# A change to a kernel

A Trainium2 kernel in Tile for eight cores. Each change is traced through the code before it is run; then its result is given, and at the end why.

## The inputs

From the reference program:

~~~python
kernel_name = 'mk_xattn_ffn_d1_seqx_r8_5b2e82'
~~~

The reference program's inputs, by name, type and shape, before any split over the cores:

~~~text
x: bfloat16 [16, 128, 128]
ctx_1024: bfloat16 [16, 128, 128]
L0_xattn_Wq: bfloat16 [128, 128]
L0_xattn_bq: bfloat16 [128]
L0_xattn_Wk: bfloat16 [128, 128]
L0_xattn_bk: bfloat16 [128]
L0_xattn_Wv: bfloat16 [128, 128]
L0_xattn_bv: bfloat16 [128]
L0_xattn_Wo: bfloat16 [128, 128]
L0_xattn_bo: bfloat16 [128]
L0_ffn_w1: bfloat16 [4, 128, 512]
L0_ffn_b1: bfloat16 [4, 512]
L0_ffn_w2: bfloat16 [4, 512, 128]
L0_ffn_b2: bfloat16 [4, 128]
L0_ffn_wr: bfloat16 [128, 4]
L0_ffn_br: bfloat16 [4]
~~~

## The kernel

This version passes the check below.

~~~python
import numpy as np
import concourse.bass as bass
import concourse.tile as tile
from concourse import mybir
BF = mybir.dt.bfloat16
F32 = mybir.dt.float32
ALU = mybir.AluOpType
ACT = mybir.ActivationFunctionType
AX = mybir.AxisListType
ET = mybir.EngineType
R8 = float(1.0 / np.sqrt(8.0))
EPS = 1e-5
CSH = 0.25
def input_shard_spec():
    sh = (("core_a", "core_b", "hbm"), None, None)
    return {"x": sh, "ctx_1024": sh}
def _bc(ap, axis, n):
    a = ap.unsqueeze(axis)
    shape = list(a.shape)
    shape[axis] = n
    return a.broadcast_to(shape)
def kernel(tc, ins, outs):
    nc = tc.nc
    out = outs[0]
    g = lambda n: ins[n]
    with (
        tc.sbuf_pool(name="sb", bufs=1) as sb,
        tc.psum_pool(name="ps", bufs=2) as ps,
    ):
        with tc.manual_schedule(engines={ET.Activation, ET.DVE, ET.PE, ET.SP, ET.Pool}):
            o_sb = body(tc, nc, g, sb, ps)
        every = [sb.tile([128, 8, 128], BF, name=f"every{b}") for b in range(2)]
        with tc.collective(replica_groups=[list(range(8))], shared_outs=[e[:] for e in every], sems=2) as cc:
            incs = [cc.remote_dma_broadcast_einops(every[b][:], o_sb[b][:], remote_sem=cc.sems[b], repeat="R p f -> S p R f") for b in range(2)]
            for b in range(2):
                cc.wait_inc(cc.sems[b], incs[b], acquire=[every[b][:]])
        for b in range(2):
            nc.sync.dma_start(out=out[:, :, :].rearrange("(r b) s d -> b s r d", b=2)[b], in_=every[b][:])
def body(tc, nc, g, sb, ps):
    V, S, PE, GP = nc.vector, nc.scalar, nc.tensor, nc.gpsimd
    def T(shape, name, dt=BF):
        return sb.tile(shape, dt, name=name)
    def P(tag, name, dt=F32):
        return ps.tile([128, 512 if dt == F32 else 1024], dt, name=name, tag=tag)
    def mm(o, l, r, start=False, stop=True):
        PE.matmul(o, l, r, start=start, stop=stop, skip_group_check=True)
    x_sb, c_sb = T([128, 2, 128], "x_sb"), T([128, 2, 128], "c_sb")
    wq, wk, wv, wo = (T([128, 128], n) for n in ("wq", "wk", "wv", "wo"))
    w1, w2 = T([128, 4, 512], "w1"), T([128, 16, 128], "w2")
    wr = T([128, 4], "wr")
    bqk = T([128, 2], "bqk")
    b1p, b2p, rowp = T([128, 512], "b1p"), T([128, 128], "b2p"), T([128, 264], "rowp")
    bvp, bop, brp = rowp[:, 0:128], rowp[:, 128:256], rowp[:, 256:260]
    D = nc.sync.dma_start
    D(out=wq[:], in_=g("L0_xattn_Wq")[:, :])
    S.dma_start(out=c_sb[:], in_=g("ctx_1024")[:, :, :].rearrange("b s d -> s b d"))
    D(out=x_sb[:], in_=g("x")[:, :, :].rearrange("b s d -> s b d"))
    S.dma_start(out=wk[:], in_=g("L0_xattn_Wk")[:, :])
    D(out=bqk[:, 1:2], in_=g("L0_xattn_bk")[:].unsqueeze(1))
    D(out=bqk[:, 0:1], in_=g("L0_xattn_bq")[:].unsqueeze(1))
    S.preload_act_table_set("natural_log_exp_and_others")
    sh = T([128, 160], "sh")
    ident = sh[:, 15:143]
    blk = T([128, 16], "blk")
    msk = T([128, 16, 32], "msk")
    kte, kto = T([128, 2, 144], "kte"), T([128, 2, 144], "kto")
    row0 = T([128, 128], "row0")
    ee = T([128, 4, 128], "ee")
    gbp = T([128, 16, 128], "gbp")
    nmk = T([128, 4, 4, 4], "nmk")
    one, on4, cen = T([128, 128], "one"), T([128, 128], "on4"), T([128, 128], "cen")
    lg = T([128, 2, 8], "lg", F32)
    mhalf, eps, ve = T([128, 1], "mhalf", F32), T([128, 1], "eps", F32), T([128, 2], "ve", F32)
    V.memset(sh[:], 0.0)
    V.memset(blk[:], 1.0)
    V.memset(msk[:], 0.0)
    V.memset(ee[:], 0.0)
    V.memset(eps[:], EPS)
    V.memset(kte[:], 0.0)
    V.memset(kto[:], 0.0)
    V.memset(rowp[:], 0.0)
    V.memset(row0[:], 0.0)
    V.memset(row0[0:1, :], 1.0)
    GP.affine_select(out=sh[:], in_=sh[:], pattern=[[-1, 160]], compare_op=ALU.not_equal, fill=1.0, base=15, channel_multiplier=1)
    GP.affine_select(out=blk[:], in_=blk[:], pattern=[[-8, 16]], compare_op=ALU.is_ge, fill=0.0, base=0, channel_multiplier=1)
    GP.affine_select(out=blk[:], in_=blk[:], pattern=[[8, 16]], compare_op=ALU.is_ge, fill=0.0, base=7, channel_multiplier=-1)
    GP.affine_select(out=msk[:], in_=msk[:], pattern=[[-1, 16], [0, 32]], compare_op=ALU.is_ge, fill=-1.0e30, base=0, channel_multiplier=1)
    blkq = T([128, 16], "blkq")
    GP.tensor_scalar(out=blkq[:], in0=blk[:], scalar1=bqk[:, 0:1], scalar2=R8, op0=ALU.mult, op1=ALU.mult)
    GP.memset(b1p[:], 0.0)
    GP.affine_select(out=ee[:], in_=ee[:], pattern=[[-1, 4], [0, 128]], compare_op=ALU.not_equal, fill=1.0 / (128 * CSH), base=0, channel_multiplier=1)
    GP.tensor_scalar(out=cen[:], in0=ident, scalar1=-1.0 / 128, scalar2=None, op0=ALU.add)
    GP.memset(mhalf[:], -0.5)
    GP.memset(on4[:], -CSH)
    GP.memset(one[:], 1.0)
    GP.memset(lg[:], -1.0e30)
    GP.memset(b2p[:], 0.0)
    GP.memset(nmk[:], 1.0)
    GP.affine_select(out=nmk[:], in_=nmk[:], pattern=[[1, 4], [0, 4], [-1, 4]], compare_op=ALU.not_equal, fill=0.0, base=0, channel_multiplier=0)
    GP.memset(gbp[:], 0.0)
    D(out=w1[:], in_=g("L0_ffn_w1")[:, :, :].rearrange("e d h -> d e h"))
    D(out=wv[:], in_=g("L0_xattn_Wv")[:, :])
    D(out=bvp[0:1, :], in_=g("L0_xattn_bv")[:].unsqueeze(0))
    D(out=b1p[0:4, :], in_=g("L0_ffn_b1")[:, :])
    D(out=wo[:], in_=g("L0_xattn_Wo")[:, :])
    D(out=bop[0:1, :], in_=g("L0_xattn_bo")[:].unsqueeze(0))
    D(out=w2[:], in_=g("L0_ffn_w2")[:, :, :].rearrange("e (j h) d -> h (e j) d", j=4))
    D(out=wr[:], in_=g("L0_ffn_wr")[:, :])
    D(out=brp[0:1, :], in_=g("L0_ffn_br")[:].unsqueeze(0))
    D(out=b2p[0:4, :], in_=g("L0_ffn_b2")[:, :])
    ws = T([128, 1], "ws", F32)
    wqc = T([128, 128], "wqc")
    V.tensor_reduce(out=ws[:], in_=wq[:], axis=AX.X, op=ALU.add)
    V.scalar_tensor_tensor(out=wqc[:], in0=ws[:].broadcast_to([128, 128]), scalar=-1.0 / 128, in1=wq[:], op0=ALU.mult, op1=ALU.add)
    cT, xT = T([128, 2, 128], "cT"), T([128, 2, 128], "xT")
    wkT, wvT, wqT, woT = (T([128, 128], n) for n in ("wkT", "wvT", "wqT", "woT"))
    st1 = T([128, 2, 6], "st1", F32)
    mv1 = T([128, 2, 2], "mv1", F32)
    ln1 = T([128, 2], "ln1", F32)
    std1, rst1 = T([128, 2], "std1", F32), T([128, 2], "rst1", F32)
    wq_p = P("tr", "wq_p", BF)
    PE.transpose(wq_p[:, 0:128], wqc[:], ident)
    S.copy(wqT[:], wq_p[:, 0:128])
    cT_p = P("tr", "cT_p", BF)
    for b in range(2):
        PE.transpose(cT_p[:, b * 128:(b + 1) * 128], c_sb[:, b, :], ident)
    V.tensor_copy(cT[:].rearrange("p b s -> p (b s)"), cT_p[:, 0:256])
    xT_p = P("o", "xT_p", BF)
    for b in range(2):
        PE.transpose(xT_p[:, b * 128:(b + 1) * 128], x_sb[:, b, :], ident)
    V.tensor_copy(xT[:].rearrange("p b s -> p (b s)"), xT_p[:, 0:256])
    wk_p = P("h", "wk_p", BF)
    PE.transpose(wk_p[:, 0:128], wk[:], ident)
    S.copy(wkT[:], wk_p[:, 0:128])
    q_p, k_p = [P("s", "q_p0"), P("o", "q_p1")], [P("h", "k_p0"), P("s", "k_p1")]
    qT = T([128, 2, 128], "qT")
    mm(q_p[0][:, 0:128], wqT[:], xT[:, 0, :], start=True)
    mm(k_p[0][:, 0:128], wkT[:], cT[:, 0, :], start=True)
    mm(q_p[1][:, 0:128], wqT[:], xT[:, 1, :], start=True)
    mm(k_p[1][:, 0:128], wkT[:], cT[:, 1, :], start=True)
    for b in range(2):
        V.bn_stats(out=st1[:, b, :], in_=x_sb[:, b, :])
    for b in range(2):
        V.bn_aggr(out=mv1[:, b, :], in_=st1[:, b, :])
    V.tensor_scalar(out=qT[:, 0, :], in0=q_p[0][:, 0:128], scalar1=R8, scalar2=None, op0=ALU.mult)
    V.tensor_scalar(out=kte[:, 0, 15:143], in0=k_p[0][:, 0:128], scalar1=bqk[:, 1:2], scalar2=None, op0=ALU.add)
    S.activation(kto[:, 0, 14:142], k_p[0][:, 0:128], ACT.Identity, bias=bqk[:, 1:2])
    S.activation(kte[:, 1, 15:143], k_p[1][:, 0:128], ACT.Identity, bias=bqk[:, 1:2])
    S.mul(qT[:, 1, :], q_p[1][:, 0:128], R8)
    S.activation(kto[:, 1, 14:142], k_p[1][:, 0:128], ACT.Identity, bias=bqk[:, 1:2])
    S.activation(ln1[:], mv1[:, :, 1], ACT.Ln, bias=eps[:])
    S.activation(std1[:], ln1[:], ACT.Exp, scale=0.5)
    S.activation(rst1[:], ln1[:], ACT.Exp, scale=-0.5)
    pr = [T([128, 16, 128], f"pr{b}") for b in range(2)]
    sc = [None, None]
    def qk_mul(b, r, u0, n):
        base = (kte, kto)[r][:, b, 2 * u0:2 * u0 + 128]
        src = bass.AP(tensor=base.tensor, offset=base.offset, ap=[base.ap[0], [2, n], [1, 128]])
        o = pr[b][:].rearrange("p (u r) s -> p r u s", r=2)[:, r, u0:u0 + n, :]
        V.tensor_tensor(out=o, in0=_bc(qT[:, b, :], 1, n), in1=src, op=ALU.mult)
    def qk_mm(b, r, u0, n):
        if sc[b] is None:
            sc[b] = P("s", f"sc{b}")
        for u in range(u0, u0 + n):
            w = 2 * u + r
            mm(sc[b][:, w * 16:w * 16 + 16], pr[b][:, w, :], blk[:], start=(w == 0), stop=False)
    dg = T([128, 2, 128], "dg")
    kb = T([128, 32], "kb")
    kbw = T([128, 2, 256], "kbw")
    v = T([128, 2, 128], "v")
    w1c = T([128, 4, 512], "w1c")
    def w1_mm(e):
        t = P("h", f"w1_p{e}")
        mm(t[:], cen[:], w1[:, e, :], start=True, stop=False)
        mm(t[:], ee[:, e, :], b1p[:])
        return t
    def w1_ev(e, t):
        S.copy(w1c[:, e, :], t[:])
    qk_mul(0, 0, 0, 8)
    qk_mul(0, 1, 0, 4)
    qk_mul(0, 1, 4, 4)
    V.tensor_scalar(out=dg[:, 0, :], in0=ident, scalar1=std1[:, 0:1], scalar2=None, op0=ALU.mult)
    qk_mul(1, 0, 0, 8)
    kb_p = P("tr", "kb_p")
    for b in range(2):
        mm(kb_p[:, b * 16:(b + 1) * 16], kte[:, b, 15:143], blkq[:], start=True)
    S.copy(kb[:], kb_p[:, 0:32])
    kbw_p = P("h", "kbw_p")
    mm(kbw_p[:], ident, msk[:].rearrange("p w c -> p (w c)"), start=True, stop=False)
    qk_mm(0, 0, 0, 8)
    for w in range(16):
        mm(kbw_p[:, w * 32:(w + 1) * 32], sh[:, w:w + 128], kb[:], stop=(w == 15))
    S.copy(kbw[:].rearrange("p b (w h) -> p w b h", h=16), kbw_p[:].rearrange("p (w b h) -> p w b h", b=2, h=16))
    qk_mm(0, 1, 0, 4)
    wv_p = P("tr", "wv_p", BF)
    PE.transpose(wv_p[:, 0:128], wv[:], ident)
    S.copy(wvT[:].rearrange("p (d h) -> p h d", d=8), wv_p[:, 0:128].rearrange("p (h d) -> p h d", d=8))
    t0 = w1_mm(0)
    qk_mm(0, 1, 4, 4)
    mm(sc[0][:, 0:256], dg[:, 0, :], kbw[:, 0, :], stop=False)
    v_p = P("tr", "v_p")
    for b in range(2):
        mm(v_p[:, b * 128:(b + 1) * 128], row0[:], bvp.rearrange("o (h d) -> o d h", d=8), start=True, stop=False)
        mm(v_p[:, b * 128:(b + 1) * 128], cT[:, b, :], wvT[:])
    S.copy(v[:].rearrange("p b c -> p (b c)"), v_p[:, 0:256])
    t1 = w1_mm(1)
    qk_mm(1, 0, 0, 8)
    nm = T([128, 2, 16], "nm")
    a = [T([128, 16, 16], f"a{b}") for b in range(2)]
    ash = [T([128, 16, 16], f"ash{b}") for b in range(2)]
    def maxes(b):
        V.tensor_reduce(out=nm[:, b, :], in_=sc[b][:, 0:256].rearrange("p (w h) -> p h w", w=16), axis=AX.X, op=ALU.max, negate=True)
        mm(sc[b][:, 0:256], ident, _bc(nm[:, b, :], 1, 16))
        S.activation(a[b][:].rearrange("p w h -> p (w h)"), sc[b][:, 0:256], ACT.Exp, scale=rst1[:, b:b + 1])
    def shifts(b):
        for h in range(2):
            ap_ = P("tr", f"ash_p{b}{h}")
            for w in range(8 * h, 8 * h + 8):
                c = (w - 8 * h) * 16
                mm(ap_[:, c:c + 16], sh[:, 30 - w:158 - w], a[b][:, w, :], start=(c == 0), stop=(c == 112))
            S.copy(ash[b][:, 8 * h:8 * h + 8, :].rearrange("p w h -> p (w h)"), ap_[:, 0:128])
    sm_p = [None, None]
    def sums(b):
        sm_p[b] = P("tr", f"sm{b}")
        for w in range(16):
            mm(sm_p[b][:, 0:16], ident, a[b][:, w, :], start=(w == 0), stop=(w == 15))
    maxes(0)
    w1_ev(0, t0)
    qk_mul(1, 1, 0, 4)
    qk_mm(1, 1, 0, 4)
    qk_mul(1, 1, 4, 4)
    V.tensor_scalar(out=dg[:, 1, :], in0=ident, scalar1=std1[:, 1:2], scalar2=None, op0=ALU.mult)
    qk_mm(1, 1, 4, 4)
    mm(sc[1][:, 0:256], dg[:, 1, :], kbw[:, 1, :], stop=False)
    shifts(0)
    maxes(1)
    w1_ev(1, t1)
    pv = [T([128, 16, 128], f"pv{b}") for b in range(2)]
    o_p = [None, None]
    def av(b, w0, n):
        if o_p[b] is None:
            o_p[b] = P("o", f"o_p{b}")
        V.tensor_tensor(
            out=pv[b][:, w0:w0 + n, :].rearrange("p w (d h) -> p w d h", h=16),
            in0=_bc(v[:, b, :].rearrange("p (d h) -> p d h", h=16), 1, n),
            in1=_bc(ash[b][:, w0:w0 + n, :], 2, 8), op=ALU.mult)
    def av_mm(b, w0, n):
        for w in range(w0, w0 + n):
            mm(o_p[b][:, 0:128], sh[:, w:w + 128], pv[b][:, w, :], start=(w == 0), stop=(w == 15))
    rc = T([128, 2, 16], "rc", F32)
    on = T([128, 2, 128], "on")
    oT = T([128, 2, 128], "oT")
    x2_p = [None, None]
    st2, mv2, rst2 = T([128, 2, 6], "st2", F32), T([128, 2, 2], "mv2", F32), T([128, 2], "rst2", F32)
    x2 = T([128, 2, 128], "x2", F32)
    xn2, xT2 = T([128, 2, 128], "xn2"), T([128, 2, 128], "xT2")
    def norm(b):
        V.reciprocal(rc[:, b, :], sm_p[b][:, 0:16])
        V.tensor_tensor(
            out=on[:, b, :].rearrange("p (h d) -> p d h", h=16),
            in0=o_p[b][:, 0:128].rearrange("p (d h) -> p d h", h=16),
            in1=_bc(rc[:, b, :], 1, 8), op=ALU.mult)
    def o_tr(b):
        t = P("tr", f"oT_p{b}", BF)
        PE.transpose(t[:, 0:128], on[:, b, :], ident)
        V.tensor_copy(oT[:, b, :], t[:, 0:128])
    def x2_seed(b):
        x2_p[b] = P("s", f"x2_p{b}")
        mm(x2_p[b][:, 0:128], ident, x_sb[:, b, :], start=True, stop=False)
        mm(x2_p[b][:, 0:128], row0[:], bop, stop=False)
    def ln2_stats(b):
        V.bn_stats(out=st2[:, b, :], in_=x2_p[b][:, 0:128])
        V.bn_aggr(out=mv2[:, b, :], in_=st2[:, b, :])
        V.tensor_scalar(out=ve[:, b:b + 1], in0=mv2[:, b, 1:2], scalar1=EPS, scalar2=None, op0=ALU.add)
        GP.tensor_tensor(out=rst2[:, b:b + 1], in0=ve[:, b:b + 1], in1=mhalf[:], op=ALU.pow)
    def ln2_norm(b):
        V.tensor_scalar(out=xn2[:, b, :], in0=x2_p[b][:, 0:128], scalar1=mv2[:, b, 0:1], scalar2=rst2[:, b:b + 1], op0=ALU.subtract, op1=ALU.mult)
    def ln2_tr(b):
        t = P("tr", f"xT2_p{b}", BF)
        PE.transpose(t[:, 0:128], xn2[:, b, :], ident)
        V.tensor_scalar(out=xT2[:, b, :], in0=t[:, 0:128], scalar1=CSH, scalar2=None, op0=ALU.add)
    gb = T([128, 4, 4], "gb")
    b1T = T([128, 4, 4], "b1T")
    rrow = T([128, 128], "rrow")
    top, hs = T([128, 2, 8], "top", F32), T([128, 2], "hs", F32)
    th, gt = T([128, 2, 4], "th", F32), T([128, 2, 4], "gt", F32)
    def router_mm(b):
        l_p = P("tr", f"l_p{b}")
        mm(l_p[:, 0:4], row0[:], brp, start=True, stop=False)
        mm(l_p[:, 0:4], on4[:], wr[:], stop=False)
        mm(l_p[:, 0:4], xT2[:, b, :], wr[:])
        return l_p
    def router(b, l_p):
        V.tensor_copy(lg[:, b, 0:4], l_p[:, 0:4])
        V.max(out=top[:, b, :], in_=lg[:, b, :])
        V.tensor_scalar(out=hs[:, b:b + 1], in0=top[:, b, 0:1], scalar1=top[:, b, 1:2], scalar2=-0.5, op0=ALU.add, op1=ALU.mult)
    def gates(b):
        S.activation(th[:, b, :], lg[:, b, 0:4], ACT.Tanh, bias=hs[:, b:b + 1])
        V.tensor_scalar(out=th[:, b, :], in0=th[:, b, :], scalar1=1.0, scalar2=0.5, op0=ALU.add, op1=ALU.mult)
        V.scalar_tensor_tensor(out=gt[:, b, :], in0=lg[:, b, 0:4], scalar=top[:, b, 1:2], in1=th[:, b, :], op0=ALU.is_ge, op1=ALU.mult)
    y_p = [None, None]
    hT = [[T([128, 512], f"hT{b}{e}") for e in range(4)] for b in range(2)]
    acc = T([128, 2, 128], "acc", F32)
    o_sb = [T([128, 128], f"o_sb{b}") for b in range(2)]
    def hw1(b, e):
        h_p = P("h", f"h{b}{e}")
        for j in range(4):
            mm(h_p[:, j * 128:(j + 1) * 128], w1c[:, e, j * 128:(j + 1) * 128], xT2[:, b, :], start=(j == 0), stop=(j == 3))
        S.activation(hT[b][e][:], h_p[:], ACT.Gelu)
    def yw2(b, e):
        if y_p[b] is None:
            y_p[b] = P("o", f"y_p{b}")
        for j in range(4):
            mm(y_p[b][:, e * 128:(e + 1) * 128], hT[b][e][:, j * 128:(j + 1) * 128], w2[:, e * 4 + j, :], start=(e == 0 and j == 0), stop=False)
        mm(y_p[b][:, e * 128:(e + 1) * 128], ee[:, e, :], rrow[:], stop=True)
    def combine(b, e):
        V.scalar_tensor_tensor(
            out=o_sb[b][:] if e == 3 else acc[:, b, :], in0=y_p[b][:, e * 128:(e + 1) * 128], scalar=gt[:, b, e:e + 1],
            in1=x2[:, b, :] if e == 0 else acc[:, b, :], op0=ALU.mult, op1=ALU.add)
    av(0, 0, 8)
    av(0, 8, 8)
    wo_p = P("h", "wo_p", BF)
    PE.transpose(wo_p[:, 0:128], wo[:], ident)
    sums(0)
    x2_seed(0)
    shifts(1)
    S.preload_act_table(ACT.Gelu)
    S.copy(woT[:], wo_p[:, 0:128])
    av_mm(0, 0, 8)
    av_mm(0, 8, 8)
    av(1, 0, 8)
    sums(1)
    x2_seed(1)
    t2 = w1_mm(2)
    w1_ev(2, t2)
    norm(0)
    av_mm(1, 0, 8)
    o_tr(0)
    av(1, 8, 4)
    mm(x2_p[0][:, 0:128], oT[:, 0, :], woT[:])
    av_mm(1, 8, 4)
    av(1, 12, 4)
    ln2_stats(0)
    av_mm(1, 12, 4)
    S.copy(x2[:, 0, :], x2_p[0][:, 0:128])
    t3 = w1_mm(3)
    w1_ev(3, t3)
    ln2_norm(0)
    norm(1)
    ln2_tr(0)
    o_tr(1)
    hw1(0, 0)
    mm(x2_p[1][:, 0:128], oT[:, 1, :], woT[:])
    S.copy(x2[:, 1, :], x2_p[1][:, 0:128])
    ln2_stats(1)
    hw1(0, 1)
    l0 = router_mm(0)
    b1T_p = P("tr", "b1T_p", BF)
    for j in range(4):
        PE.transpose(b1T_p[:, j * 128:(j + 1) * 128], b1p[:, j * 128:(j + 1) * 128], ident)
    S.activation(gb[:], b1T_p[:, 0:512].rearrange("p (j e) -> p e j", j=4)[:, 0:4, :], ACT.Gelu)
    router(0, l0)
    ln2_norm(1)
    V.tensor_tensor(out=gbp[:, :, 0:4], in0=_bc(gb[:].rearrange("p e j -> p (e j)"), 2, 4), in1=nmk[:].rearrange("p e j f -> p (e j) f"), op=ALU.mult)
    hw1(0, 2)
    ln2_tr(1)
    gates(0)
    c_p = P("tr", "c_p")
    mm(c_p[:, 0:128], one[:], b2p[:], start=True, stop=False)
    for k in range(16):
        mm(c_p[:, 0:128], gbp[:, k, :], w2[:, k, :], stop=(k == 15))
    V.tensor_scalar(out=rrow[:], in0=c_p[:, 0:128], scalar1=128 * CSH, scalar2=None, op0=ALU.mult)
    yw2(0, 0)
    hw1(0, 3)
    yw2(0, 1)
    l1 = router_mm(1)
    combine(0, 0)
    router(1, l1)
    combine(0, 1)
    hw1(1, 0)
    yw2(0, 2)
    combine(0, 2)
    gates(1)
    hw1(1, 1)
    yw2(0, 3)
    combine(0, 3)
    hw1(1, 2)
    yw2(1, 0)
    hw1(1, 3)
    yw2(1, 1)
    combine(1, 0)
    yw2(1, 2)
    combine(1, 1)
    yw2(1, 3)
    combine(1, 2)
    combine(1, 3)
    return o_sb
~~~

## The check

Each version is built for the chip and then run in the instruction-level simulator with its race detector on. The run must end, and the outputs must be finite and agree with the reference within bounds. A version can fail by a data race, a semaphore race, a deadlock, NaN or inf, wrong values, a read of memory that it has not written, or a refusal by the build. The simulator fills memory that was never written with NaN and refuses most reads of bytes that still belong to an earlier tile. Tile gives a tile its slot at its first write; tiles of one tag take their slots in the order in which the code first writes them, while other ready work may be reordered; a deadlock over slots is found when the kernel is built.

## Change 1, to the kernel above

~~~diff
--- before.py
+++ after.py
@@ -62,7 +62,7 @@
     sh = T([128, 160], "sh")
     ident = sh[:, 15:143]
     blk = T([128, 16], "blk")
-    msk = T([128, 16, 32], "msk")
+    msk = T([128, 16, 16], "msk")
     kte, kto = T([128, 2, 144], "kte"), T([128, 2, 144], "kto")
     row0 = T([128, 128], "row0")
     ee = T([128, 4, 128], "ee")
@@ -71,6 +71,8 @@
     one, on4, cen = T([128, 128], "one"), T([128, 128], "on4"), T([128, 128], "cen")
     lg = T([128, 2, 8], "lg", F32)
     mhalf, eps, ve = T([128, 1], "mhalf", F32), T([128, 1], "eps", F32), T([128, 2], "ve", F32)
+    zz = T([128, 128], "zz")
+    V.memset(zz[:], 0.0)
     V.memset(sh[:], 0.0)
     V.memset(blk[:], 1.0)
     V.memset(msk[:], 0.0)
@@ -81,23 +83,21 @@
     V.memset(rowp[:], 0.0)
     V.memset(row0[:], 0.0)
     V.memset(row0[0:1, :], 1.0)
+    V.memset(b1p[:], 0.0)
     GP.affine_select(out=sh[:], in_=sh[:], pattern=[[-1, 160]], compare_op=ALU.not_equal, fill=1.0, base=15, channel_multiplier=1)
     GP.affine_select(out=blk[:], in_=blk[:], pattern=[[-8, 16]], compare_op=ALU.is_ge, fill=0.0, base=0, channel_multiplier=1)
     GP.affine_select(out=blk[:], in_=blk[:], pattern=[[8, 16]], compare_op=ALU.is_ge, fill=0.0, base=7, channel_multiplier=-1)
-    GP.affine_select(out=msk[:], in_=msk[:], pattern=[[-1, 16], [0, 32]], compare_op=ALU.is_ge, fill=-1.0e30, base=0, channel_multiplier=1)
+    GP.affine_select(out=msk[:], in_=msk[:], pattern=[[-1, 16], [0, 16]], compare_op=ALU.is_ge, fill=-1.0e30, base=0, channel_multiplier=1)
+    GP.affine_select(out=ee[:], in_=ee[:], pattern=[[-1, 4], [0, 128]], compare_op=ALU.not_equal, fill=1.0 / (128 * CSH), base=0, channel_multiplier=1)
+    GP.tensor_scalar(out=cen[:], in0=ident, scalar1=-1.0 / 128, scalar2=None, op0=ALU.add)
     blkq = T([128, 16], "blkq")
     GP.tensor_scalar(out=blkq[:], in0=blk[:], scalar1=bqk[:, 0:1], scalar2=R8, op0=ALU.mult, op1=ALU.mult)
-    GP.memset(b1p[:], 0.0)
-    GP.affine_select(out=ee[:], in_=ee[:], pattern=[[-1, 4], [0, 128]], compare_op=ALU.not_equal, fill=1.0 / (128 * CSH), base=0, channel_multiplier=1)
-    GP.tensor_scalar(out=cen[:], in0=ident, scalar1=-1.0 / 128, scalar2=None, op0=ALU.add)
     GP.memset(mhalf[:], -0.5)
     GP.memset(on4[:], -CSH)
     GP.memset(one[:], 1.0)
     GP.memset(lg[:], -1.0e30)
     GP.memset(b2p[:], 0.0)
     GP.memset(nmk[:], 1.0)
-    GP.affine_select(out=nmk[:], in_=nmk[:], pattern=[[1, 4], [0, 4], [-1, 4]], compare_op=ALU.not_equal, fill=0.0, base=0, channel_multiplier=0)
-    GP.memset(gbp[:], 0.0)
     D(out=w1[:], in_=g("L0_ffn_w1")[:, :, :].rearrange("e d h -> d e h"))
     D(out=wv[:], in_=g("L0_xattn_Wv")[:, :])
     D(out=bvp[0:1, :], in_=g("L0_xattn_bv")[:].unsqueeze(0))
@@ -118,6 +118,11 @@
     mv1 = T([128, 2, 2], "mv1", F32)
     ln1 = T([128, 2], "ln1", F32)
     std1, rst1 = T([128, 2], "std1", F32), T([128, 2], "rst1", F32)
+    dmy = P("o", "dmy")
+    def warm(n, t):
+        for _ in range(n):
+            mm(t[:, 384:512], zz[:], zz[:], start=True)
+    warm(24, dmy)
     wq_p = P("tr", "wq_p", BF)
     PE.transpose(wq_p[:, 0:128], wqc[:], ident)
     S.copy(wqT[:], wq_p[:, 0:128])
@@ -129,28 +134,23 @@
     for b in range(2):
         PE.transpose(xT_p[:, b * 128:(b + 1) * 128], x_sb[:, b, :], ident)
     V.tensor_copy(xT[:].rearrange("p b s -> p (b s)"), xT_p[:, 0:256])
-    wk_p = P("h", "wk_p", BF)
+    wk_p = P("o", "wk_p", BF)
     PE.transpose(wk_p[:, 0:128], wk[:], ident)
     S.copy(wkT[:], wk_p[:, 0:128])
-    q_p, k_p = [P("s", "q_p0"), P("o", "q_p1")], [P("h", "k_p0"), P("s", "k_p1")]
+    q_p, k_p = [P("s", "q_p0"), P("s", "q_p1")], [P("h", "k_p0e"), P("h", "k_p0o"), P("o", "k_p1")]
     qT = T([128, 2, 128], "qT")
+    warm(4, q_p[0])
     mm(q_p[0][:, 0:128], wqT[:], xT[:, 0, :], start=True)
-    mm(k_p[0][:, 0:128], wkT[:], cT[:, 0, :], start=True)
+    for i in range(2):
+        mm(k_p[i][:, 0:128], wkT[:], cT[:, 0, :], start=True)
+    mm(k_p[2][:, 0:128], wkT[:], cT[:, 1, :], start=True)
     mm(q_p[1][:, 0:128], wqT[:], xT[:, 1, :], start=True)
-    mm(k_p[1][:, 0:128], wkT[:], cT[:, 1, :], start=True)
     for b in range(2):
         V.bn_stats(out=st1[:, b, :], in_=x_sb[:, b, :])
-    for b in range(2):
-        V.bn_aggr(out=mv1[:, b, :], in_=st1[:, b, :])
-    V.tensor_scalar(out=qT[:, 0, :], in0=q_p[0][:, 0:128], scalar1=R8, scalar2=None, op0=ALU.mult)
     V.tensor_scalar(out=kte[:, 0, 15:143], in0=k_p[0][:, 0:128], scalar1=bqk[:, 1:2], scalar2=None, op0=ALU.add)
-    S.activation(kto[:, 0, 14:142], k_p[0][:, 0:128], ACT.Identity, bias=bqk[:, 1:2])
-    S.activation(kte[:, 1, 15:143], k_p[1][:, 0:128], ACT.Identity, bias=bqk[:, 1:2])
-    S.mul(qT[:, 1, :], q_p[1][:, 0:128], R8)
-    S.activation(kto[:, 1, 14:142], k_p[1][:, 0:128], ACT.Identity, bias=bqk[:, 1:2])
-    S.activation(ln1[:], mv1[:, :, 1], ACT.Ln, bias=eps[:])
-    S.activation(std1[:], ln1[:], ACT.Exp, scale=0.5)
-    S.activation(rst1[:], ln1[:], ACT.Exp, scale=-0.5)
+    S.mul(qT[:, 0, :], q_p[0][:, 0:128], R8)
+    S.activation(kto[:, 0, 14:142], k_p[1][:, 0:128], ACT.Identity, bias=bqk[:, 1:2])
+    S.activation(kte[:, 1, 15:143], k_p[2][:, 0:128], ACT.Identity, bias=bqk[:, 1:2])
     pr = [T([128, 16, 128], f"pr{b}") for b in range(2)]
     sc = [None, None]
     def qk_mul(b, r, u0, n):
@@ -178,24 +178,45 @@
         S.copy(w1c[:, e, :], t[:])
     qk_mul(0, 0, 0, 8)
     qk_mul(0, 1, 0, 4)
+    for b in range(2):
+        V.bn_aggr(out=mv1[:, b, :], in_=st1[:, b, :])
     qk_mul(0, 1, 4, 4)
-    V.tensor_scalar(out=dg[:, 0, :], in0=ident, scalar1=std1[:, 0:1], scalar2=None, op0=ALU.mult)
+    kb_p, kbw_p = [None, None], [None, None]
+    def kb_mm(b):
+        kb_p[b] = P("tr", f"kb_p{b}")
+        mm(kb_p[b][:, 0:16], kte[:, b, 15:143], blkq[:], start=True)
+        S.copy(kb[:, b * 16:(b + 1) * 16], kb_p[b][:, 0:16])
+    def kbw_seed(b):
+        kbw_p[b] = P("h", f"kbw_p{b}")
+        mm(kbw_p[b][:, 0:256], ident, msk[:].rearrange("p w c -> p (w c)"), start=True, stop=False)
+    def kbw_mm(b):
+        for w in range(16):
+            mm(kbw_p[b][:, w * 16:(w + 1) * 16], sh[:, w:w + 128], kb[:, b * 16:(b + 1) * 16], stop=(w == 15))
+    def kbw_ev(b):
+        S.copy(kbw[:, b, :], kbw_p[b][:, 0:256])
+    kb_mm(0)
+    kbw_seed(0)
+    kbw_seed(1)
+    kbw_mm(0)
+    S.mul(qT[:, 1, :], q_p[1][:, 0:128], R8)
+    S.activation(kto[:, 1, 14:142], k_p[2][:, 0:128], ACT.Identity, bias=bqk[:, 1:2])
+    kbw_ev(0)
+    S.activation(ln1[:], mv1[:, :, 1], ACT.Ln, bias=eps[:])
+    S.activation(std1[:], ln1[:], ACT.Exp, scale=0.5)
+    S.activation(rst1[:], ln1[:], ACT.Exp, scale=-0.5)
+    for b in range(2):
+        GP.tensor_scalar(out=dg[:, b, :], in0=ident, scalar1=std1[:, b:b + 1], scalar2=None, op0=ALU.mult)
+    GP.affine_select(out=nmk[:], in_=nmk[:], pattern=[[1, 4], [0, 4], [-1, 4]], compare_op=ALU.not_equal, fill=0.0, base=0, channel_multiplier=0)
+    GP.memset(gbp[:], 0.0)
     qk_mul(1, 0, 0, 8)
-    kb_p = P("tr", "kb_p")
-    for b in range(2):
-        mm(kb_p[:, b * 16:(b + 1) * 16], kte[:, b, 15:143], blkq[:], start=True)
-    S.copy(kb[:], kb_p[:, 0:32])
-    kbw_p = P("h", "kbw_p")
-    mm(kbw_p[:], ident, msk[:].rearrange("p w c -> p (w c)"), start=True, stop=False)
     qk_mm(0, 0, 0, 8)
-    for w in range(16):
-        mm(kbw_p[:, w * 32:(w + 1) * 32], sh[:, w:w + 128], kb[:], stop=(w == 15))
-    S.copy(kbw[:].rearrange("p b (w h) -> p w b h", h=16), kbw_p[:].rearrange("p (w b h) -> p w b h", b=2, h=16))
+    kb_mm(1)
     qk_mm(0, 1, 0, 4)
+    kbw_mm(1)
     wv_p = P("tr", "wv_p", BF)
     PE.transpose(wv_p[:, 0:128], wv[:], ident)
     S.copy(wvT[:].rearrange("p (d h) -> p h d", d=8), wv_p[:, 0:128].rearrange("p (h d) -> p h d", d=8))
-    t0 = w1_mm(0)
+    kbw_ev(1)
     qk_mm(0, 1, 4, 4)
     mm(sc[0][:, 0:256], dg[:, 0, :], kbw[:, 0, :], stop=False)
     v_p = P("tr", "v_p")
@@ -203,7 +224,8 @@
         mm(v_p[:, b * 128:(b + 1) * 128], row0[:], bvp.rearrange("o (h d) -> o d h", d=8), start=True, stop=False)
         mm(v_p[:, b * 128:(b + 1) * 128], cT[:, b, :], wvT[:])
     S.copy(v[:].rearrange("p b c -> p (b c)"), v_p[:, 0:256])
-    t1 = w1_mm(1)
+    t0 = w1_mm(0)
+    w1_ev(0, t0)
     qk_mm(1, 0, 0, 8)
     nm = T([128, 2, 16], "nm")
     a = [T([128, 16, 16], f"a{b}") for b in range(2)]
@@ -219,22 +241,18 @@
                 c = (w - 8 * h) * 16
                 mm(ap_[:, c:c + 16], sh[:, 30 - w:158 - w], a[b][:, w, :], start=(c == 0), stop=(c == 112))
             S.copy(ash[b][:, 8 * h:8 * h + 8, :].rearrange("p w h -> p (w h)"), ap_[:, 0:128])
-    sm_p = [None, None]
-    def sums(b):
-        sm_p[b] = P("tr", f"sm{b}")
-        for w in range(16):
-            mm(sm_p[b][:, 0:16], ident, a[b][:, w, :], start=(w == 0), stop=(w == 15))
     maxes(0)
-    w1_ev(0, t0)
+    t1 = w1_mm(1)
+    w1_ev(1, t1)
     qk_mul(1, 1, 0, 4)
     qk_mm(1, 1, 0, 4)
     qk_mul(1, 1, 4, 4)
-    V.tensor_scalar(out=dg[:, 1, :], in0=ident, scalar1=std1[:, 1:2], scalar2=None, op0=ALU.mult)
     qk_mm(1, 1, 4, 4)
     mm(sc[1][:, 0:256], dg[:, 1, :], kbw[:, 1, :], stop=False)
     shifts(0)
     maxes(1)
-    w1_ev(1, t1)
+    t2 = w1_mm(2)
+    w1_ev(2, t2)
     pv = [T([128, 16, 128], f"pv{b}") for b in range(2)]
     o_p = [None, None]
     def av(b, w0, n):
@@ -246,7 +264,10 @@
             in1=_bc(ash[b][:, w0:w0 + n, :], 2, 8), op=ALU.mult)
     def av_mm(b, w0, n):
         for w in range(w0, w0 + n):
-            mm(o_p[b][:, 0:128], sh[:, w:w + 128], pv[b][:, w, :], start=(w == 0), stop=(w == 15))
+            mm(o_p[b][:, 0:128], sh[:, w:w + 128], pv[b][:, w, :], start=(w == 0), stop=False)
+    def sums(b):
+        for w in range(16):
+            mm(o_p[b][:, 128:144], ident, a[b][:, w, :], stop=(w == 15))
     rc = T([128, 2, 16], "rc", F32)
     on = T([128, 2, 128], "on")
     oT = T([128, 2, 128], "oT")
@@ -255,7 +276,7 @@
     x2 = T([128, 2, 128], "x2", F32)
     xn2, xT2 = T([128, 2, 128], "xn2"), T([128, 2, 128], "xT2")
     def norm(b):
-        V.reciprocal(rc[:, b, :], sm_p[b][:, 0:16])
+        V.reciprocal(rc[:, b, :], o_p[b][:, 128:144])
         V.tensor_tensor(
             out=on[:, b, :].rearrange("p (h d) -> p d h", h=16),
             in0=o_p[b][:, 0:128].rearrange("p (d h) -> p d h", h=16),
@@ -298,7 +319,7 @@
         S.activation(th[:, b, :], lg[:, b, 0:4], ACT.Tanh, bias=hs[:, b:b + 1])
         V.tensor_scalar(out=th[:, b, :], in0=th[:, b, :], scalar1=1.0, scalar2=0.5, op0=ALU.add, op1=ALU.mult)
         V.scalar_tensor_tensor(out=gt[:, b, :], in0=lg[:, b, 0:4], scalar=top[:, b, 1:2], in1=th[:, b, :], op0=ALU.is_ge, op1=ALU.mult)
-    y_p = [None, None]
+    y_p, yv = [[], []], {}
     hT = [[T([128, 512], f"hT{b}{e}") for e in range(4)] for b in range(2)]
     acc = T([128, 2, 128], "acc", F32)
     o_sb = [T([128, 128], f"o_sb{b}") for b in range(2)]
@@ -307,91 +328,94 @@
         for j in range(4):
             mm(h_p[:, j * 128:(j + 1) * 128], w1c[:, e, j * 128:(j + 1) * 128], xT2[:, b, :], start=(j == 0), stop=(j == 3))
         S.activation(hT[b][e][:], h_p[:], ACT.Gelu)
-    def yw2(b, e):
-        if y_p[b] is None:
-            y_p[b] = P("o", f"y_p{b}")
+    def yw2(b, e, tag=None):
+        if tag:
+            y_p[b] += [(P(tag, f"y_p{b}{e}"), e)]
+        t, e0 = y_p[b][-1]
+        yv[b, e] = t[:, (e - e0) * 128:(e - e0 + 1) * 128]
         for j in range(4):
-            mm(y_p[b][:, e * 128:(e + 1) * 128], hT[b][e][:, j * 128:(j + 1) * 128], w2[:, e * 4 + j, :], start=(e == 0 and j == 0), stop=False)
-        mm(y_p[b][:, e * 128:(e + 1) * 128], ee[:, e, :], rrow[:], stop=True)
+            mm(yv[b, e], hT[b][e][:, j * 128:(j + 1) * 128], w2[:, e * 4 + j, :], start=(e == e0 and j == 0), stop=False)
+        mm(yv[b, e], ee[:, e, :], rrow[:], stop=True)
     def combine(b, e):
         V.scalar_tensor_tensor(
-            out=o_sb[b][:] if e == 3 else acc[:, b, :], in0=y_p[b][:, e * 128:(e + 1) * 128], scalar=gt[:, b, e:e + 1],
+            out=o_sb[b][:] if e == 3 else acc[:, b, :], in0=yv[b, e], scalar=gt[:, b, e:e + 1],
             in1=x2[:, b, :] if e == 0 else acc[:, b, :], op0=ALU.mult, op1=ALU.add)
     av(0, 0, 8)
     av(0, 8, 8)
-    wo_p = P("h", "wo_p", BF)
+    shifts(1)
+    t3 = w1_mm(3)
+    w1_ev(3, t3)
+    wo_p = P("tr", "wo_p", BF)
     PE.transpose(wo_p[:, 0:128], wo[:], ident)
+    S.copy(woT[:], wo_p[:, 0:128])
+    b1T_p = P("tr", "b1T_p", BF)
+    for j in range(4):
+        PE.transpose(b1T_p[:, j * 128:(j + 1) * 128], b1p[:, j * 128:(j + 1) * 128], ident)
+    S.copy(b1T[:], b1T_p[:, 0:512].rearrange("p (j e) -> p e j", j=4)[:, 0:4, :])
+    S.preload_act_table(ACT.Gelu)
+    S.activation(gb[:], b1T[:], ACT.Gelu)
+    av_mm(0, 0, 8)
+    av_mm(0, 8, 8)
     sums(0)
     x2_seed(0)
-    shifts(1)
-    S.preload_act_table(ACT.Gelu)
-    S.copy(woT[:], wo_p[:, 0:128])
-    av_mm(0, 0, 8)
-    av_mm(0, 8, 8)
     av(1, 0, 8)
-    sums(1)
-    x2_seed(1)
-    t2 = w1_mm(2)
-    w1_ev(2, t2)
     norm(0)
     av_mm(1, 0, 8)
+    x2_seed(1)
     o_tr(0)
     av(1, 8, 4)
     mm(x2_p[0][:, 0:128], oT[:, 0, :], woT[:])
     av_mm(1, 8, 4)
+    sums(1)
+    V.tensor_tensor(out=gbp[:, :, 0:4], in0=_bc(gb[:].rearrange("p e j -> p (e j)"), 2, 4), in1=nmk[:].rearrange("p e j f -> p (e j) f"), op=ALU.mult)
     av(1, 12, 4)
     ln2_stats(0)
     av_mm(1, 12, 4)
     S.copy(x2[:, 0, :], x2_p[0][:, 0:128])
-    t3 = w1_mm(3)
-    w1_ev(3, t3)
+    c_p = P("h", "c_p")
+    mm(c_p[:, 0:128], one[:], b2p[:], start=True, stop=False)
+    for k in range(8):
+        mm(c_p[:, 0:128], gbp[:, k, :], w2[:, k, :], stop=False)
+    norm(1)
     ln2_norm(0)
-    norm(1)
+    o_tr(1)
+    mm(x2_p[1][:, 0:128], oT[:, 1, :], woT[:])
     ln2_tr(0)
-    o_tr(1)
     hw1(0, 0)
-    mm(x2_p[1][:, 0:128], oT[:, 1, :], woT[:])
+    ln2_stats(1)
     S.copy(x2[:, 1, :], x2_p[1][:, 0:128])
-    ln2_stats(1)
+    for k in range(8, 16):
+        mm(c_p[:, 0:128], gbp[:, k, :], w2[:, k, :], stop=(k == 15))
+    V.tensor_scalar(out=rrow[:], in0=c_p[:, 0:128], scalar1=128 * CSH, scalar2=None, op0=ALU.mult)
     hw1(0, 1)
     l0 = router_mm(0)
-    b1T_p = P("tr", "b1T_p", BF)
-    for j in range(4):
-        PE.transpose(b1T_p[:, j * 128:(j + 1) * 128], b1p[:, j * 128:(j + 1) * 128], ident)
-    S.activation(gb[:], b1T_p[:, 0:512].rearrange("p (j e) -> p e j", j=4)[:, 0:4, :], ACT.Gelu)
+    yw2(0, 0, "o")
     router(0, l0)
     ln2_norm(1)
-    V.tensor_tensor(out=gbp[:, :, 0:4], in0=_bc(gb[:].rearrange("p e j -> p (e j)"), 2, 4), in1=nmk[:].rearrange("p e j f -> p (e j) f"), op=ALU.mult)
     hw1(0, 2)
     ln2_tr(1)
     gates(0)
-    c_p = P("tr", "c_p")
-    mm(c_p[:, 0:128], one[:], b2p[:], start=True, stop=False)
-    for k in range(16):
-        mm(c_p[:, 0:128], gbp[:, k, :], w2[:, k, :], stop=(k == 15))
-    V.tensor_scalar(out=rrow[:], in0=c_p[:, 0:128], scalar1=128 * CSH, scalar2=None, op0=ALU.mult)
-    yw2(0, 0)
+    yw2(0, 1)
     hw1(0, 3)
-    yw2(0, 1)
+    yw2(0, 2, "s")
     l1 = router_mm(1)
     combine(0, 0)
     router(1, l1)
     combine(0, 1)
     hw1(1, 0)
-    yw2(0, 2)
+    yw2(0, 3)
+    hw1(1, 1)
+    gates(1)
     combine(0, 2)
-    gates(1)
-    hw1(1, 1)
-    yw2(0, 3)
     combine(0, 3)
+    yw2(1, 0, "o")
     hw1(1, 2)
-    yw2(1, 0)
+    yw2(1, 1)
     hw1(1, 3)
-    yw2(1, 1)
+    yw2(1, 2, "s")
     combine(1, 0)
-    yw2(1, 2)
     combine(1, 1)
-    yw2(1, 3)
+    yw2(1, 3, "tr")
     combine(1, 2)
     combine(1, 3)
     return o_sb
~~~

### Trace

1. The hunks in order.
- `msk` shrinks to [128,16,16]. New `zz` [128,128] BF is zeroed on DVE.
- `b1p` memset moves from Pool to DVE. Pool's `ee`/`cen` move ahead of `blkq`, and the `nmk` select and `gbp` memset move later.
- `warm(24, dmy)` writes a new tag "o" tile; `warm(4, q_p[0])` writes tag "s".
- `wk_p` moves to "o", `q_p1` to "s", `k_p` becomes three tiles (h, h, o); evacuations are reshuffled.
- `kb`/`kbw` split per batch; `dg` moves to Pool.
- `w1_mm` calls are reordered; `sums` moves into `o_p[b][:, 128:144]`.
- `y_p` splits over tags o, s and tr.
- The tail is reordered: `b1T` copied out, `c_p` moved to "h" and cut in two.

2. Mask and new constants. The pattern `[[-1, 16], [0, 16]]` covers 16*16 = 256 elements per partition, matching the tile, with the same value p - w. `zz` adds 256 B while `msk` drops from 1024 B to 512 B, so space falls. `V.memset(b1p[:], 0.0)` precedes `D(out=b1p[0:4, :]`, so the DMA lands on top of the zeros.

3. Pool order. `ee` is zeroed by DVE before its select; `cen` reads `ident`, selected first. `blkq` waits on the `bqk` DMA, issued earlier. `nmk` is memset to 1.0 before its later select, and `gbp` is zeroed before DVE writes `gbp[:, :, 0:4]`. Is Pool legal for `dg`? Its operands are `ident`, `std1` and `dg`, all SBUF; no PSUM is touched, which the Trainium skill (PSUM) forbids to GpSimd. `std1` is written by the Exp just above it.

4. Warm-up. `mm(t[:, 384:512], zz[:], zz[:], start=True)` is one 128-column FP32 output inside a 512-column bank. On `q_p[0]` the four warm matmuls precede the real `start=True` write to 0:128, and nobody reads 384:512. `dmy` has no reader, so its release depends only on PE writes.

5. Tag "o", first writes: dmy, xT_p, wk_p, k_p1, o_p0, o_p1, y_p00, y_p10. With two slots, each from the third on needs a slot that an earlier tile has released, checked here as that of the tile two before.
- wk_p waits for dmy (PE, earlier). k_p1 waits for xT_p, read by the `xT` copy, earlier.
- o_p0 waits for wk_p's S copy. o_p1 waits for k_p1, read by `kte[:, 1]` and `kto[:, 1]`, both well before.
- y_p00 waits for `norm(0)`, y_p10 for `norm(1)`; both are earlier in the code. No cycle.

6. Tag "h": k_p0e, k_p0o, kbw_p0, kbw_p1, w1_p0..3, c_p, h00, h01, and so on.
- kbw_p0 waits for DVE `kte[:, 0]`; kbw_p1 waits for S `kto[:, 0]`; both precede the seeds.
- w1_p0 waits for `kbw_ev(0)`; w1_p1 waits for `kbw_ev(1)`, which stands before `t0`.
- w1_p2 and w1_p3 wait for w1 evacuations 0 and 1, now directly after their matmuls. c_p waits for w1_p2, h00 for w1_p3.
- h01 is the suspect: does it need c_p freed while c_p is half done? The second half, `for k in range(8, 16)`, and the `rrow` read both come before `hw1(0, 1)`. Closed.

7. Tag "s": q_p0, q_p1, sc0, sc1, x2_p0, x2_p1, y_p02, y_p12. sc0 waits for `S.mul(qT[:, 0, :]`. sc1 waits for `S.mul(qT[:, 1, :]`, placed after `kbw_mm(0)`; sc1's first write is `qk_mm(1, 0, 0, 8)`, later. x2_p0 and x2_p1 wait for the two Exp reads in `maxes`. y_p02 waits for `ln2_norm(0)`, y_p12 for `ln2_norm(1)`; both earlier.

8. Tag "tr": wq_p, cT_p, kb_p0, kb_p1, wv_p, v_p, four ash tiles, wo_p, b1T_p, oT_p0, oT_p1, xT2_p0, l_p0, xT2_p1, l_p1, y_p13. Every reader of the tile two back precedes: l_p0 waits for the oT_p1 copy in `o_tr(1)`, l_p1 for `router(0, l0)`, y_p13 for the xT2_p1 evacuation. All waits point backwards in the code, so per-engine program order cannot close a loop.

9. K and kbw values. k_p[0] and k_p[1] both hold batch 0, and k_p[2] batch 1; `kto[:, 0]` reads k_p[1], `kte[:, 1]` and `kto[:, 1]` read k_p[2]. For kbw, w=0 writes 0:16, w=8 writes 128:144, w=15 writes 240:256, over a 256-column seed with `start=True`. Layout (w h) matches `kbw[:, b, :]`, the same order the old rearrange produced. The kb slice for batch 1 is copied by `kb_mm(1)` before `kbw_mm(1)`. `qk_mul(1, 0, 0, 8)` follows the `qT[:, 1]` write, and `qk_mul(1, 1, ...)` follows the `kto[:, 1]` write.

10. `sums` without a start. Does `o_p[b][:, 128:144]` add onto old data? `av_mm` at w=0 has `start=True`; by the Trainium skill (PSUM) that clears the bits over the whole 2 KiB bank on the written quadrants, all four here. Columns 128:144 are then clear: w=0 of `sums` overwrites, w=1..15 add. For batch 0 all 16 av matmuls come first. For batch 1 `sums(1)` falls between w=11 and w=12 of `av_mm`; those later matmuls use `start=False`, so nothing clears the sums, and the bits of 0:128 remain set, so 12..15 add.

11. The stop flags. `sums(1)` ends with stop true, then av w=12..15 run with stop false and `norm(1)` reads. The skill says last_mm acts as 0x0, and `mm` passes `skip_group_check=True`. The bits alone decide, so the values are complete. `norm(1)` stands after `av_mm(1, 12, 4)`.

12. `yw2`. For batch 0, e=0 opens the "o" tile with e0=0 and starts at j=0; e=1 uses 128:256 with start false, whose bits are clear. e=2 opens "s" with e0=2, columns 0:128, start; e=3 uses 128:256. For batch 1, e=3 opens "tr" with e0=3 and its own start. `yv[b, e]` is set before each `combine`. `combine(0, 0)` follows `yw2(0, 1)` in the same tile, and Tile orders same-bank accesses within a tile. `y_p[b] +=` mutates a subscript, so no local name is unbound.

13. Bias path. `b1T_p` is transposed from `b1p`, copied to `b1T` [128,4,4], then Gelu goes to `gb`; the shapes match the old path and the PSUM source was already BF16. `gbp` is filled before the first `c_p` loop. `rrow` is written before `yw2(0, 0, "o")`. The Gelu preload follows the last Exp, in `maxes(1)`; copies afterwards are filler functions held by every set.

14. Remaining names. `sm_p` has no surviving reader; t0 to t3 are each made before their evacuation; `woT` is copied before its use after `o_tr(0)`; `x2[:, 1]` is copied before `combine(1, 0)`. `hw1(b, e)` finds all four `w1c` slices written.

15. Weighing: no fault survives. The riskiest new access is `sums` sharing the `o_p` bank; it is closed by `start=(w == 0)` on the av matmul that clears the bank beforehand, with no later start there. The residual doubt is the unread `dmy` tile. The forecast is a pass.

Verdict before the run: it passes the check (chance of passing: 89 in 100).

### Result

The version passed the check.

## Why change 1 passed

A near version read memory that it had not written, or went out of bounds:

~~~text
concourse.bass_interp.WorkerFailure: Worker process crashed during simulation: 1 (exit code 1), 2 (exit code 1), 3 (exit code 1), 4 (exit code 1), 5 (exit code 1), 6 (exit code 1), 7 (exit code 1), 8 (exit code 1)
Worker 1 raised RuntimeError: Attempt to read data for sbuf tensor qT_240 (id: 50) accessed memory that's uninitialized
(The other workers' errors are in this exception's `raised`, and on stderr.)
~~~

From that version to this one:

~~~diff
--- before.py
+++ after.py
@@ -182,5 +182,4 @@
         V.bn_aggr(out=mv1[:, b, :], in_=st1[:, b, :])
     qk_mul(0, 1, 4, 4)
-    qk_mul(1, 0, 0, 8)
     kb_p, kbw_p = [None, None], [None, None]
     def kb_mm(b):
@@ -210,4 +209,5 @@
     GP.affine_select(out=nmk[:], in_=nmk[:], pattern=[[1, 4], [0, 4], [-1, 4]], compare_op=ALU.not_equal, fill=0.0, base=0, channel_multiplier=0)
     GP.memset(gbp[:], 0.0)
+    qk_mul(1, 0, 0, 8)
     qk_mm(0, 0, 0, 8)
     kb_mm(1)
~~~

The change moves `S.mul(qT[:, 1, :], q_p[1][:, 0:128], R8)` from before the products to after `kbw_mm(0)`. Its first reader, `qk_mul(1, 0, 0, 8)`, takes `_bc(qT[:, b, :], 1, n)` with b = 1, so the read must come later in the code than the scale. The passing order keeps that: the call stands after `GP.memset(gbp[:], 0.0)`, below the `S.mul`.

The near version put the same call straight after `qk_mul(0, 1, 4, 4)`, above `kb_mm`. There `qT[:, 0, :]` had been written and `qT[:, 1, :]` had not. A dependency on a write exists only when the write is traced before the read, so nothing made DVE wait, and the simulator reported `qT_240` as uninitialized. The message names the tensor but not the instruction; `qk_mul(1, 0, 0, 8)` must be the reader, since it is the only line that differs and the version with it below the `S.mul` passes. Its other operand, columns 0 to 141 of `kte[:, 1, :]`, was already written in both versions, by the memset and by the activation into `kte[:, 1, 15:143]`.

The sums also hold. They share the bank of `o_p[b]`, whose only start is `start=(w == 0)` in `av_mm`. The PSUM page of the Trainium skill says such a matmul clears the bits of the whole 2 KiB bank, so columns 128:144 are overwritten once and then accumulated.

On a chip. No chip run of this version is shown, and a pass in the simulator leaves that open.

The trace in hindsight. Step 9 decided it: "`qk_mul(1, 0, 0, 8)` follows the `qT[:, 1]` write", which is the very order the near version lacked. Step 15 ranked the shared `o_p` bank as the riskiest access instead; that risk was real and rightly closed in step 10, but the fault that the near run shows is in the order on `qT`. The pass settles, in the simulator, the doubt left over `dmy`, a tile that is written and released unread, and the slot chains of steps 5 to 8.

To carry over. When an evacuation of one batch is moved later to shorten an engine's queue, find every read of that slice and check that it still comes after the write in the code, slice by slice, since a write to the other batch's slice covers nothing.
